# A change to a kernel

A Trainium2 kernel in raw Bass. Each change is traced through the code before it is run; then its result is given, and at the end why.

## The inputs

From the reference program:

~~~python
kernel_name = 'mk_gnn_resnorm_d1_gnn_r8_62d724'
~~~

The reference program's inputs, by name, type and shape:

~~~text
x: float32 [8192, 256]
src: int32 [131072]
dst: int32 [131072]
edge_attr_64: float32 [131072, 64]
L0_gnn_w_e: float32 [64, 256]
L0_gnn_b_e: float32 [256]
L0_gnn_w1: float32 [256, 256]
L0_gnn_b1: float32 [256]
L0_gnn_w2: float32 [256, 256]
L0_gnn_b2: float32 [256]
L0_gnn_bn1_g: float32 [256]
L0_gnn_bn1_b: float32 [256]
L0_gnn_in_w: float32 [768, 256]
L0_gnn_in_b: float32 [768]
L0_gnn_out_w: float32 [256, 256]
L0_gnn_out_b: float32 [256]
L0_gnn_bn2_g: float32 [256]
L0_gnn_bn2_b: float32 [256]
L0_gnn_m_w1: float32 [256, 512]
L0_gnn_m_b1: float32 [512]
L0_gnn_m_w2: float32 [512, 256]
L0_gnn_m_b2: float32 [256]
L0_gnn_bn3_g: float32 [256]
L0_gnn_bn3_b: float32 [256]
~~~

## The kernel

This version passes the check below. Parts that the changes do not touch are left out, as marked.

~~~python
from contextlib import ExitStack
import concourse.bass as bass
from concourse import mybir
fp32 = mybir.dt.float32
i32 = mybir.dt.int32
ALU = mybir.AluOpType
ACT = mybir.ActivationFunctionType
AX = mybir.AxisListType
N, C, E, ED = 8192, 256, 131072, 64
H, NPG = 4, 32
DH = C // H
CC = C // 128
P = 128
TG = 8
GE = TG * P
NG = E // GE
PG = TG // 2
NP = NG * PG
IT = 32
GI = NG // IT
TI = GI * PG // 2
ND = NP // 2
NB = N // IT
NX = 7
NM = 8
NEA = 3
AHEAD = 3
SLACK = 1
BN_SCALE = 1.0 / (1.0 + 1e-5) ** 0.5
LN_EPS = 1e-5
PER = N // NG
SUB = 4
TS = TG // SUB
W = P // SUB
GW = 2 * NPG
FULL = 512
NJ = N // FULL
RB = FULL // P
V_INB, V_B1, V_B2, V_G1, V_A1, V_OB, V_G2, V_A2, V_MB1, V_MB2, V_G3, V_A3 = (
    0, 6, 8, 10, 12, 14, 16, 18, 20, 24, 26, 28)
NV = 30
NXT, NOT = 3, 2
ROWS, LOADED = 2 * P, 16
SP_ROWS, SP_TURNS, SP_LEAD = 8, 242, 9
ACT_ROWS, ACT_CYCLE, ACT_LEAD = 3, 83, 6
SCALE_TURN, FOLD_TURN, BIAS_TURN = 9, 11, 12
HEADS = {"q": (0, 1), "k": (2, 3), "sc": (4, 6), "soft": (5, 7), "v": (8, 9), "av": (11, 13)}
HEADS_EARLY = {"q": (0, 1), "k": (2, 3), "sc": (4, 5), "soft": (5, 6), "v": (7, 8), "av": (9, 10)}
def heads_base(J):
    return max(16 * J - 12, 12 * J)
BLOCKS = [(FULL * J, FULL) for J in range(12)] + [
    (6144 + 256 * n, 256) for n in range(6)] + [(7680 + 128 * n, 128) for n in range(4)]
NODES = {"w1": (0, 1), "B": (3, 5), "z": (4, 6), "m1": (7, 8, 9, 10), "m2": (11, 13),
         "T": (14, 15), "log": (15, 16), "y": (16, 17), "xn": (8, 9), "out": (17, 18)}
NODES_256 = {"w1": (0,), "B": (1,), "z": (2,), "m1": (2, 3), "m2": (4,), "T": (5,), "log": (6,),
             "y": (7,), "xn": (2,), "out": (8,)}
FIRST_256 = {12: 211, 13: 217, 14: 223, 15: 229, 16: 235, 17: 243}
NODES_128 = {
    18: {"w1": (247,), "B": (248,), "z": (249,), "m1": (249,), "m2": (250,), "T": (251,),
         "log": (252,), "y": (253,), "xn": (247,), "out": (254,)},
    19: {"w1": (250,), "B": (251,), "z": (252,), "m1": (252,), "m2": (253,), "T": (254,),
         "log": (255,), "y": (256,), "xn": (), "out": (257,)},
    20: {"w1": (254,), "B": (255,), "z": (256,), "m1": (256,), "m2": (257,), "T": (258,),
         "log": (259,), "y": (260,), "xn": (252,), "out": (261,)},
    21: {"w1": (256,), "B": (257,), "z": (258,), "m1": (258,), "m2": (259,), "T": (260,),
         "log": (260,), "y": (261,), "xn": (), "out": (262,)},
}
LASTB = 21
SUMS = {2 * n + 1: n for n in range(NG)}
TURNS = 264
CHUNKS = {"w1": CC, "B": CC, "m1": 2 * CC, "m2": CC}
def sp_turn(i):
    return 1 + i * SP_TURNS // (SP_ROWS * ROWS)
def act_turn(i):
    return 3 + i // ROWS * ACT_CYCLE + i % ROWS * (ACT_CYCLE - ACT_LEAD - 1) // ROWS
FETCHED = [2 * (sp_turn(ROWS * (n + 1) - 1) + SP_LEAD) + 1 for n in range(SP_ROWS)]
FETCHED += [2 * (act_turn(ROWS * (n + 1) - 1) + ACT_LEAD) for n in range(ACT_ROWS)]
GATHERED = [q for q in range(NP) if q not in FETCHED]
def uses(b, stage):
    w = BLOCKS[b][1]
    if stage == "T":
        return max(1, w // 256)
    return max(1, CHUNKS[stage] * w // FULL)
def before(b, stage):
    return sum(uses(n, stage) for n in range(b))
def chunks(b, stage, use):
    w = BLOCKS[b][1]
    per = CHUNKS[stage] // uses(b, stage)
    return [(per * use + n, slice(n * w, (n + 1) * w)) for n in range(per)]
def nodes_in(turn, stages):
    found = []
    for b in range(len(BLOCKS)):
        if b < 12:
            plan, base = NODES, 16 * b + 19
        elif b < 18:
            plan, base = NODES_256, FIRST_256[b]
        else:
            plan, base = NODES_128[b], 0
        found += [(b, s, n) for s in stages for n, at in enumerate(plan[s]) if base + at == turn]
    return found
def heads_in(turn, stages):
    found = []
    for J in range(NJ):
        plan = HEADS_EARLY if J < 3 else HEADS
        found += [(J, s, n) for s in stages for n, at in enumerate(plan[s])
                  if heads_base(J) + at == turn]
    return found
def covering(first, last):
    return max(b for b, (n0, w) in enumerate(BLOCKS) if n0 < last and n0 + w > first)
def stores_before(unit):
    return sum(2 if 256 * u >= 7680 else 1 for u in range(unit % 2, unit, 2))
class Kept:
    pass
def gnn_layer(nc, t, out):
    k = Kept()
    k.t, k.out = t, out
    k.sum_dram = nc.dram_tensor("sum_dram", (N, C), fp32, kind="Internal").ap()
    k.oT_dram = nc.dram_tensor("oT_dram", (IT, P, CC, NB), fp32, kind="Internal").ap()
    with ExitStack() as ctx:
        def sb(name, shape, dt=fp32):
            return ctx.enter_context(nc.sbuf_tensor(name, shape, dt))
        k.bank = [ctx.enter_context(nc.psum_tensor(f"bank{n}", [P, 512], fp32)) for n in range(8)]
        k.EA, k.G = k.bank[0:4], k.bank[4]
        k.X = k.bank[5:8]
        k.XA, k.XN, k.KB = k.X
# ... lines 126 to 138 left out
        k.iwT, k.owT = sb("iwT", [P, CC, 3 * C]), sb("owT", [P, CC, C])
        k.w1, k.w2 = sb("w1", [P, CC, C]), sb("w2", [P, CC, C])
        k.m1, k.m2 = sb("m1", [P, CC, 2 * C]), sb("m2", [P, 4, C])
# ... lines 142 to 156 left out
        k.oT = sb("oT", [P, NOT, CC, FULL])
        k.h1, k.o = sb("h1", [P, CC, FULL]), sb("o", [P, CC, FULL])
        k.z, k.h2 = sb("z", [P, CC, FULL]), sb("h2", [P, 4, FULL])
        k.xn = sb("xn", [P, 2, 2, C])
# ... lines 161 to 168 left out
def program(nc, k):
    t, EA, G, KB = k.t, k.EA, k.G, k.KB
    aggT, ident, vecT, s12 = k.aggT, k.ident, k.vecT, k.s12
    xg, ea, msg, onehot = k.xg, k.ea, k.msg, k.onehot
    with ExitStack() as ctx:
        def sem(name):
            return ctx.enter_context(nc.semaphore(name))
# ... lines 176 to 197 left out
        s_sc, s_dif, s_exp, s_prob, s_soft = (sem(n) for n in (
            "s_scores", "s_scores_shifted", "s_exp", "s_probs", "s_softmax_chain"))
        s_av, s_oc = sem("s_attention_out"), sem("s_attention_out_copied")
        s_ost = [sem(f"s_oT_stored_{n}") for n in range(NOT)]
        s_p1, s_h1, s_p2, s_o, s_z = (sem(n) for n in ("s_w1_product", "s_h1", "s_w2_product",
                                                       "s_out_made", "s_z"))
        s_p3, s_h2, s_p4, s_yT, s_t = (sem(n) for n in (
            "s_m1_product", "s_h2", "s_m2_product", "s_yT", "s_y_transposed"))
        s_xn = [sem(f"s_x_rows_{n}") for n in range(2)]
        s_r, s_st, s_mv, s_log, s_root, s_rs, s_y = (sem(n) for n in (
            "s_row", "s_stats", "s_variance", "s_log_variance", "s_root", "s_rstd_chain", "s_y"))
        s_out = [sem(f"s_out_stored_{n}") for n in range(2)]
        s_go = sem("s_general_go")
        g = General(sem)
        block = ctx.enter_context(nc.Block())
        x_blocks = t["x"].rearrange("(i b p) c -> i p b c", b=2, p=P)
        def cols(b):
            w = BLOCKS[b][1]
            at = 0 if w == FULL else b % 2 * 256
            return slice(at, at + w)
        def part(b):
            n0, w = BLOCKS[b]
            return n0 // FULL, slice(n0 % FULL, n0 % FULL + w)
        def rows(b, use):
            n0, w = BLOCKS[b]
            first = n0 % 256 // P
            return n0 // 256 + use, slice(first, first + min(w, 256) // P)
        def bank(b, stage):
            if b == LASTB:
                return EA[("w1", "B", "m1", "m2", "T").index(stage) % 4]
            return k.XA if b in (18, 20) else k.XN
        def row_buffer(n):
            return n % 2 if n < SP_ROWS else 2
        def load_rows(n, i, engine):
            at = (n % (P * LOADED // ROWS)) * (ROWS // LOADED) + i // LOADED
            col = n // (P * LOADED // ROWS) * LOADED
            _, of = nc.values_load_multi_w_load_instructions(
                k.of_rows[at:at + 1, col:col + LOADED], engines=(engine,), min_val=0, max_val=N - 1,
                skip_runtime_bounds_check_because="src holds numbers of rows of x")
            return of
        @block.sync
        def _(sp):
            of_row = [()]
            def fetch_row(n, i):
                if n == 0 and i == 0:
                    sp.wait_ge(s_of_rows, 16)
                if n >= 2 and i == 0:
                    sp.wait_ge(s_seed, FETCHED[n - 2] + 1)
                if i % LOADED == 0:
                    of_row[0] = load_rows(n, i, mybir.EngineType.SP)
                two, e = i // P, i % P
                sp.dma_start(k.rows[e:e + 1, row_buffer(n), two * C:(two + 1) * C],
                             t["x"][bass.ds(of_row[0][i % LOADED], 1), :]
                             ).then_inc(s_row[n][two], 16)
            def load_ea(n):
                if n >= NEA:
                    sp.wait_ge(s_prod, 2 * (n - NEA) + 2)
                sp.dma_start(ea[:, n % NEA, :], t["ea"][n, :, :]).then_inc(s_ea[n % NEA], 16)
            def load_xT(J):
                if J >= NXT:
                    last = covering((J - NXT) * FULL, (J - NXT + 1) * FULL)
                    sp.wait_ge(s_o, before(last + 1, "B"))
                for two in range(2):
                    sp.dma_start(k.xT[:, J % NXT, :, two * NB:(two + 1) * NB],
                                 t["xT"][2 * J + two, :, :, :]).then_inc(s_xT[J % NXT], 16)
            def preload(i):
                if i >= 2:
                    sp.wait_ge(s_pre[i % 2], 16 * (i // 2))
                sp.dma_start(aggT[:, :, i * NB:(i + 1) * NB],
                             t["xT"][i, :, :, :]).then_inc(s_pre[i % 2], 16)
# ... lines 268 to 277 left out
            for turn in range(TURNS):
                i, p = turn // TI, turn % TI
                if turn % 2 == 1 and turn // 2 + 2 < NG:
                    load_ea(turn // 2 + 2)
                if p == 3 and i + AHEAD < IT:
                    preload(i + AHEAD)
                if turn in (2, 12):
                    load_xT(1 if turn == 2 else 2)
                if turn % 16 == 13 and NXT <= (turn + 19) // 16 < NJ:
                    load_xT((turn + 19) // 16)
                for J, _, pair in heads_in(turn - 1, ("av",)):
                    sp.wait_ge(s_oc, 2 * J + pair + 1)
                    sp.dma_start(k.oT_dram[2 * J + pair, :, :, :],
                                 k.oT[:, J % NOT, :, pair * NB:(pair + 1) * NB]
                                 ).then_inc(s_ost[J % NOT], 16)
                for b, stage, use in nodes_in(turn, ("out", "xn")):
                    unit, sub = rows(b, use)
                    if stage == "out":
                        row = BLOCKS[b][0] + use * 256
                        count = (sub.stop - sub.start) * P
                        sp.wait_ge(s_y, before(b, "T") + use + 1)
                        sp.dma_start(k.out[row:row + count, :].rearrange("(b p) c -> p b c", p=P),
                                     k.y[:, unit % 2, sub, :]).then_inc(s_out[unit % 2], 16)
                    else:
                        if unit < 2:
                            sp.wait_ge(s_scaled, 1)
                        else:
                            sp.wait_ge(s_out[unit % 2], 16 * stores_before(unit))
                        sp.dma_start(k.xn[:, unit % 2, :, :], x_blocks[unit, :, :, :]
                                     ).then_inc(s_xn[unit % 2], 16)
                for row in range(SP_ROWS * ROWS):
                    if sp_turn(row) == turn:
                        fetch_row(row // ROWS, row % ROWS)
            def stored():
                for n in range(2):
                    sp.wait_ge(s_out[n], 16 * stores_before(IT + n))
                for n in range(NOT):
                    sp.wait_ge(s_ost[n], 16 * (IT // NOT))
            with sp.If(sp.value_load(k.bad_i[0:1, 0:1], min_val=0, max_val=1) > 0):
                stored()
# ... lines 318 to 321 left out
        def _(pool):
# ... lines 323 to 327 left out
            nc.gpsimd.iota(k.iota[:, :], [[1, W]], base=0, channel_multiplier=0,
                           allow_small_or_imprecise_dtypes=True).then_inc(s_ident, 1)
            nc.gpsimd.iota(k.even[:, :], [[1, 1]], base=0, channel_multiplier=PER,
                           allow_small_or_imprecise_dtypes=True).then_inc(s_ident, 1)
            for slot, q in enumerate(GATHERED):
                if slot == 0:
# ... lines 334 to 349 left out
        def _(act):
# ... lines 351 to 355 left out
            act.dma_start(k.gammas[:, :, :], t["gammas"]).then_inc(s_gam, 16)
            act.dma_start(k.owT[:, :, :], t["out_w"]).then_inc(s_ow, 16)
            act.dma_start(k.w1[:, :, :], t["w1"]).then_inc(s_w1, 16)
            act.dma_start(k.w2[:, :, :], t["w2"]).then_inc(s_w2, 16)
            act.dma_start(k.m1[:, :, :], t["m1"]).then_inc(s_m1, 16)
            act.dma_start(k.m2[:, :, :], t["m2"]).then_inc(s_m2, 16)
            of_row = [()]
            def fetch_row(n, i):
                if n == SP_ROWS and i == 0:
                    act.wait_ge(s_of_rows, 16)
                if n > SP_ROWS and i == 0:
                    act.wait_ge(s_seed, FETCHED[n - 1] + 1)
                if i % LOADED == 0:
                    of_row[0] = load_rows(n, i, mybir.EngineType.Activation)
                two, e = i // P, i % P
                act.dma_start(k.rows[e:e + 1, row_buffer(n), two * C:(two + 1) * C],
                              t["x"][bass.ds(of_row[0][i % LOADED], 1), :]
                              ).then_inc(s_row[n][two], 16)
            def message(q):
                act.wait_ge(s_prod, q // 2 + 1)
                nc.scalar.activation(msg[:, q % NM, :], EA[q % 4][:, :], ACT.Relu
                                     ).then_inc(s_msg, 1)
            def copy_agg(n):
                act.wait_ge(s_seg, n + 1)
                nc.scalar.copy(k.agg[:, :], G[:, 0:C]).then_inc(s_agg, 1)
            def attention(J, stage, n):
                X = k.XA
# ... lines 383 to 407 left out
                if stage == "av":
                    act.wait_ge(s_av, 2 * J + n + 1)
                    if J >= NOT and n == 0:
                        act.wait_ge(s_ost[J % NOT], 32 * (J // NOT))
                    nc.scalar.copy(k.oT[:, J % NOT, :, n * NB:(n + 1) * NB],
                                   X[:, :].rearrange("p (c n) -> p c n", c=CC)).then_inc(s_oc, 1)
            def node(b, stage, use):
                at = cols(b)
                if stage == "w1":
                    act.wait_ge(s_p1, before(b, "w1") + use + 1)
                    for c, of in chunks(b, "w1", use):
                        ins = nc.scalar.activation(k.h1[:, c, at], bank(b, "w1")[:, of], ACT.Relu,
                                                   bias=vecT[:, V_B1 + c:V_B1 + c + 1])
                    ins.then_inc(s_h1, 1)
                if stage == "z":
                    act.wait_ge(s_o, before(b, "B") + use + 1)
                    if b == 0 and use == 0:
                        act.wait_ge(s_bias, 1)
                    for c, _ in chunks(b, "B", use):
                        ins = nc.scalar.activation(k.z[:, c, at], k.o[:, c, at], ACT.Identity,
                                                   bias=k.c3[:, c:c + 1], scale=s12[:, 4 + c:5 + c])
                    ins.then_inc(s_z, 1)
                if stage == "m1":
                    act.wait_ge(s_p3, before(b, "m1") + use + 1)
                    for c, of in chunks(b, "m1", use):
                        ins = nc.scalar.activation(k.h2[:, c, at], bank(b, "m1")[:, of], ACT.Relu,
                                                   bias=k.mb1[:, c:c + 1])
                    ins.then_inc(s_h2, 1)
                if stage == "log":
                    v = before(b, "T") + use
                    _, sub = rows(b, use)
                    act.wait_ge(s_mv, v + 1)
                    nc.scalar.activation(k.logv[:, v % 2, sub], k.mv[:, v % 2, sub, 1], ACT.Ln,
                                         bias=k.eps[:, 0:1]).then_inc(s_log, 1)
                    act.wait_ge(s_log, v + 1)
                    nc.scalar.activation(k.root[:, v % 2, sub], k.logv[:, v % 2, sub], ACT.Exp,
                                         scale=-0.5).then_inc(s_root, 1)
# ... lines 445 to 461 left out
        def _(dve):
            made, soft = [0], [0]
            def step_of(ins):
                ins.then_inc(s_own, 1)
                made[0] += 1
            def settle():
                dve.wait_ge(s_own, made[0])
            def soft_of(ins):
                ins.then_inc(s_soft, 1)
                soft[0] += 1
            lo, hi, base, bad, span, off = (k.lohi[:, n, :] for n in range(6))
            even = k.even[:, 0:1].to_broadcast([P, SUB])
            X = k.XN
# ... lines 475 to 513 left out
            def weights(turn):
                if turn == SCALE_TURN:
                    dve.wait_ge(s_gam, 16)
                    dve.wait_ge(s_ow, 16)
                    dve.wait_ge(s_w2, 16)
                    dve.wait_ge(s_m2, 16)
                    for n, (w, blocks) in enumerate(((k.w2, CC), (k.owT, CC), (k.m2, 4))):
                        ins = nc.vector.scalar_tensor_tensor(
                            w[:, :, :], w[:, :, :], BN_SCALE,
                            k.gammas[:, n:n + 1, :].to_broadcast([P, blocks, C]),
                            ALU.mult, ALU.mult)
                    ins.then_inc(s_scaled, 1)
                    dve.wait_ge(s_vec, 16)
                    for n, v in enumerate((V_G1, V_G2, V_G3)):
                        ins = nc.vector.tensor_scalar(s12[:, 2 * n:2 * n + 2], vecT[:, v:v + 2],
                                                      BN_SCALE, None, ALU.mult)
                    step_of(ins)
                if turn == FOLD_TURN:
                    settle()
                    nc.vector.tensor_tensor(s12[:, 6:8], s12[:, 0:2], s12[:, 2:4], ALU.add)
                    nc.vector.tensor_tensor(k.c0[:, :], s12[:, 0:2], vecT[:, V_B2:V_B2 + 2],
                                            ALU.mult)
                    nc.vector.tensor_tensor(k.fold[:, :], s12[:, 2:4], vecT[:, V_OB:V_OB + 2],
                                            ALU.mult)
                    step_of(nc.vector.tensor_tensor(k.c3[:, :], vecT[:, V_A1:V_A1 + 2],
                                                    vecT[:, V_A2:V_A2 + 2], ALU.add))
                    settle()
                    step_of(nc.vector.tensor_tensor(k.c0[:, :], k.c0[:, :], k.fold[:, :], ALU.add))
                    settle()
                    step_of(nc.vector.tensor_tensor(k.c0[:, :], k.c0[:, :], k.c3[:, :], ALU.add))
                    settle()
                    dve.wait_ge(s_fold, 1)
                    nc.vector.tensor_tensor(k.c0[:, :], k.c0[:, :], X[:, 0:2], ALU.add
                                            ).then_inc(s_c0, 1)
                    dve.wait_ge(s_c0, 1)
                    step_of(nc.vector.tensor_tensor(k.c3[:, :], k.c0[:, :],
                                                    vecT[:, V_MB2:V_MB2 + 2], ALU.add))
                    settle()
                    step_of(nc.vector.tensor_tensor(k.c3[:, :], k.c3[:, :], s12[:, 4:6], ALU.mult))
                    settle()
                    nc.vector.tensor_tensor(k.c3[:, :], k.c3[:, :], vecT[:, V_A3:V_A3 + 2],
                                            ALU.add)
                if turn == BIAS_TURN:
                    dve.wait_ge(s_mc, 1)
                    nc.vector.tensor_tensor(k.mb1[:, :], X[:, 4:8], vecT[:, V_MB1:V_MB1 + 4],
                                            ALU.add).then_inc(s_bias, 1)
# ... lines 560 to 578 left out
            def make_onehot(n):
                if n >= 2:
                    dve.wait_ge(s_seg, n - 1)
                nc.vector.tensor_tensor(
                    onehot[:, n % 2, :, :],
                    KB[:, C:C + W].unsqueeze(1).to_broadcast([P, TG, W]),
                    k.rel[:, n, :].unsqueeze(2).to_broadcast([P, TG, W]),
                    ALU.is_equal).then_inc(s_oh, 1)
            def add_agg(n):
# ... lines 588 to 600 left out
                for sub in range(SUB):
# ... lines 602 to 604 left out
                    nc.vector.tensor_tensor(window, sums[:, :, sub * W:(sub + 1) * W], window,
                                            ALU.add
                                            ).then_inc(s_added if sub == SUB - 1 else s_part, 1)
            def attention(J, stage, n):
                quarter = [slice(m * NPG, (m + 1) * NPG) for m in range(P // NPG)]
# ... lines 610 to 624 left out
                if stage == "soft":
# ... lines 626 to 639 left out
                    ins.then_inc(s_prob, 1)
            def node(b, stage, use):
                at = cols(b)
                J, of_slab = part(b)
                if stage == "B":
                    dve.wait_ge(s_p2, before(b, "B") + use + 1)
                    for c, of in chunks(b, "B", use):
                        ins = nc.vector.scalar_tensor_tensor(
                            k.o[:, c, at], k.xT[:, J % NXT, c, of_slab], s12[:, 6 + c:7 + c],
                            bank(b, "B")[:, of], ALU.mult, ALU.add)
                    ins.then_inc(s_o, 1)
                if stage == "m2":
                    dve.wait_ge(s_p4, before(b, "m2") + use + 1)
                    if use == 0:
                        dve.wait_ge(s_z, before(b + 1, "B"))
                    for c, of in chunks(b, "m2", use):
                        ins = nc.vector.tensor_tensor(k.z[:, c, at], bank(b, "m2")[:, of],
                                                      k.z[:, c, at], ALU.add)
                    ins.then_inc(s_yT, 1)
                if stage not in ("T", "y"):
                    return
                unit, sub = rows(b, use)
                v, count = before(b, "T") + use, sub.stop - sub.start
                row = k.y[:, unit % 2, sub, :]
                stats, mv = k.stats[:, v % 2, sub, :], k.mv[:, v % 2, sub, :]
                if stage == "T":
                    dve.wait_ge(s_t, v + 1)
                    dve.wait_ge(s_xn[unit % 2], 16 * (unit // 2 + 1))
                    nc.vector.tensor_tensor(row, bank(b, "T")[:, 0:count * C].rearrange(
                        "p (b c) -> p b c", c=C), row, ALU.add).then_inc(s_r, 1)
                    dve.wait_ge(s_r, v + 1)
                    for n in range(count):
                        ins = nc.vector.bn_stats(stats[:, n, :], row[:, n, :])
                    ins.then_inc(s_st, 1)
                    dve.wait_ge(s_st, v + 1)
                    for n in range(count):
                        ins = nc.vector.bn_aggr(mv[:, n, :], stats[:, n, :])
                    ins.then_inc(s_mv, 1)
                if stage == "y":
                    root, fix, rstd = k.root[:, v % 2, sub], k.fix[:, sub], k.rstd[:, sub]
                    dve.wait_ge(s_root, v + 1)
                    nc.vector.scalar_tensor_tensor(fix, root, -0.5, root, ALU.mult, ALU.mult
                                                   ).then_inc(s_rs, 1)
                    dve.wait_ge(s_rs, 3 * v + 1)
                    nc.vector.scalar_tensor_tensor(fix, mv[:, :, 1], LN_EPS, fix, ALU.add, ALU.mult
                                                   ).then_inc(s_rs, 1)
                    dve.wait_ge(s_rs, 3 * v + 2)
                    nc.vector.scalar_tensor_tensor(rstd, fix, 1.5, root, ALU.add, ALU.mult
                                                   ).then_inc(s_rs, 1)
                    dve.wait_ge(s_rs, 3 * v + 3)
                    for n in range(count):
                        m = sub.start + n
                        ins = nc.vector.tensor_scalar(row[:, n, :], row[:, n, :], mv[:, n, 0:1],
                                                      k.rstd[:, m:m + 1], ALU.subtract, ALU.mult)
                    ins.then_inc(s_y, 1)
# ... lines 695 to 720 left out
        def _(pe):
            def product(to, blocks, stationary, moving, start=True, stop=True, skip=False):
                for c in range(blocks):
                    ins = nc.tensor.matmul(to, stationary(c), moving(c),
                                           start=start and c == 0, stop=stop and c == blocks - 1,
                                           skip_group_check=skip)
                return ins
            X = k.XN
# ... lines 729 to 741 left out
            pe.wait_ge(s_we, 16)
            def products(d):
                n, h = d // 2, d % 2
                if h == 0:
                    pe.wait_ge(s_ea[n % NEA], 16 * (n // NEA + 1))
                pe.wait_ge(s_seed, 2 * d + 2)
                for two in range(2):
                    for pair in range(2):
                        rows = slice(pair * ED, (pair + 1) * ED)
                        at = (2 * h + two) * P
                        ins = nc.tensor.matmul(EA[(2 * d + pair) % 4][:, two * C:(two + 1) * C],
                                               ea[rows, n % NEA, at:at + P], k.we[rows, :],
                                               start=False, stop=True,
                                               skip_group_check=True)
                ins.then_inc(s_prod, 1)
            def sum_group(n):
                pe.wait_ge(s_msg, PG * (n + 1))
                pe.wait_ge(s_oh, n + 1)
                if n:
                    pe.wait_ge(s_added, n)
                for tile in range(TS):
                    for sub in range(SUB):
                        at = sub * TS + tile
                        q, two = PG * n + at // 2, at % 2
                        ins = nc.tensor.matmul(G[sub * W:(sub + 1) * W, 0:C],
                                               onehot[:, n % 2, at, :],
                                               msg[:, q % NM, two * C:(two + 1) * C],
                                               start=tile == 0, stop=tile == TS - 1)
                ins.then_inc(s_seg, 1)
            def transpose_agg(n):
                pe.wait_ge(s_agg, n + 1)
                for c in range(CC):
                    ins = nc.tensor.transpose(G[:, c * P:(c + 1) * P],
                                              k.agg[:, c * P:(c + 1) * P], ident[:, :])
                ins.then_inc(s_aggT, 1)
            def weights(turn):
                if turn == FOLD_TURN:
                    pe.wait_ge(s_scaled, 1)
                    pe.wait_ge(s_vec, 16)
                    pe.wait_ge(s_spread, 1)
                    for b in range(CC):
                        ins = product(X[:, b:b + 1], CC,
                                      lambda c: k.owT[:, c, b * P:(b + 1) * P],
                                      lambda c: vecT[:, V_INB + 4 + c:V_INB + 5 + c])
                    ins.then_inc(s_fold, 1)
                if turn == BIAS_TURN:
                    pe.wait_ge(s_c0, 1)
                    pe.wait_ge(s_m1, 16)
                    for b in range(4):
                        ins = product(X[:, 4 + b:5 + b], CC,
                                      lambda c: k.m1[:, c, b * P:(b + 1) * P],
                                      lambda c: k.c0[:, c:c + 1])
                    ins.then_inc(s_mc, 1)
            def attention(J, stage, n):
                xT, XA = k.xT[:, J % NXT, :, :], k.XA
                if stage in ("q", "k"):
                    m = n if stage == "q" else 2 + n
                    if m == 0:
                        if J == 0:
                            pe.wait_ge(s_in, 16)
                        else:
                            pe.wait_ge(s_oc, 2 * J)
                        pe.wait_ge(s_xT[J % NXT], 32 * (J // NXT + 1))
                    else:
                        pe.wait_ge(s_qkc, 4 * J + m)
                    product(XA[:, :], CC, lambda c: k.iwT[:, c, m * P:(m + 1) * P],
                            lambda c: xT[:, c, :]).then_inc(s_qk, 1)
                if stage == "sc":
                    if n == 0:
# ... lines 811 to 824 left out
                if stage == "v":
# ... lines 826 to 829 left out
                    for b in range(2):
                        r = (2 * n + b) * P
                        ins = product(XA[:, b * C:(b + 1) * C], CC,
                                      lambda c: xT[:, c, r:r + P],
                                      lambda c: k.iwT[:, c, 2 * C:3 * C])
                    ins.then_inc(s_v, 1)
                if stage == "av":
                    if n == 0:
                        pe.wait_ge(s_vc, 2 * J + 2)
                    else:
                        pe.wait_ge(s_oc, 2 * J + 1)
                    pe.wait_ge(s_prob, 2 * J + n + 1)
                    for b in range(2):
                        for h in range(H):
                            at, col = DH * (h % 2), h // 2 * NB + b * P
                            ins = nc.tensor.matmul(XA[at:at + DH, col:col + P],
                                                   k.vn[:, 2 * n + b, h * DH:(h + 1) * DH],
                                                   k.probT[:, n, b * H + h, :],
                                                   start=True, stop=True)
                    ins.then_inc(s_av, 1)
            def node(b, stage, use):
                n0, w = BLOCKS[b]
                at, to = cols(b), bank(b, stage)
                J, of_slab = part(b)
                if stage == "w1":
                    if use:
                        pe.wait_ge(s_h1, before(b, "w1") + use)
                    else:
                        if b == 0:
                            pe.wait_ge(s_w1, 16)
                            pe.wait_ge(s_bias, 1)
                        elif b < 18:
                            pe.wait_ge(s_r, before(b, "T"))
                        elif b == 18:
                            pe.wait_ge(s_oc, 2 * NJ)
                        elif b < LASTB:
                            pe.wait_ge(s_r, before(b - 1, "T"))
                        pe.wait_ge(s_added, min((n0 + w) // PER + SLACK, NG))
                    for c, of in chunks(b, "w1", use):
                        ins = product(to[:, of], CC, lambda a: k.w1[:, a, c * P:(c + 1) * P],
                                      lambda a: aggT[:, a, n0:n0 + w])
                    ins.then_inc(s_p1, 1)
                if stage == "B":
                    early = b == LASTB
                    if use:
                        pe.wait_ge(s_o, before(b, "B") + use)
                    else:
                        pe.wait_ge(s_oc, (n0 + w + NB - 1) // NB)
                    if early:
                        for c, of in chunks(b, "B", use):
                            product(to[:, of], CC, lambda a: k.owT[:, a, c * P:(c + 1) * P],
                                    lambda a: k.oT[:, J % NOT, a, of_slab], start=c == 0,
                                    stop=False, skip=True)
                    if not use:
                        pe.wait_ge(s_h1, before(b + 1, "w1"))
                    for c, of in chunks(b, "B", use):
                        if not early:
                            product(to[:, of], CC, lambda a: k.owT[:, a, c * P:(c + 1) * P],
                                    lambda a: k.oT[:, J % NOT, a, of_slab], stop=False)
                        ins = product(to[:, of], CC, lambda a: k.w2[:, a, c * P:(c + 1) * P],
                                      lambda a: k.h1[:, a, at], start=False, skip=early)
                    ins.then_inc(s_p2, 1)
                if stage == "m1":
                    if use:
                        pe.wait_ge(s_h2, before(b, "m1") + use)
                    else:
                        pe.wait_ge(s_o, before(b + 1, "B"))
                    for c, of in chunks(b, "m1", use):
                        ins = product(to[:, of], CC, lambda a: k.m1[:, a, c * P:(c + 1) * P],
                                      lambda a: k.o[:, a, at])
                    ins.then_inc(s_p3, 1)
                if stage == "m2":
                    if use:
                        pe.wait_ge(s_yT, before(b, "m2") + use)
                    else:
                        pe.wait_ge(s_h2, before(b + 1, "m1"))
                    for c, of in chunks(b, "m2", use):
                        ins = product(to[:, of], 4, lambda a: k.m2[:, a, c * P:(c + 1) * P],
                                      lambda a: k.h2[:, a, at])
                    ins.then_inc(s_p4, 1)
                if stage == "T":
                    if use:
                        pe.wait_ge(s_r, before(b, "T") + use)
                    else:
                        pe.wait_ge(s_yT, before(b + 1, "m2"))
                    for n in range(min(w, 256) // P):
                        row = at.start + use * 256 + n * P
                        for c in range(CC):
                            ins = nc.tensor.transpose(to[:, n * C + c * P:n * C + (c + 1) * P],
                                                      k.z[:, c, row:row + P], ident[:, :])
                    ins.then_inc(s_t, 1)
            for turn in range(TURNS):
                if turn < ND:
                    products(turn)
                if turn - 1 in SUMS:
                    transpose_agg(SUMS[turn - 1])
                weights(turn)
                for J, stage, n in heads_in(turn, ("q", "k", "sc", "v", "av")):
                    attention(J, stage, n)
                for b, stage, use in nodes_in(turn, ("T", "m2", "m1", "B", "w1")):
                    node(b, stage, use)
                if turn in SUMS:
                    sum_group(SUMS[turn])
            with pe.If(pe.value_load(k.bad_i[0:1, 0:1], min_val=0, max_val=1) > 0):
                pe.wait_ge(s_go, 1)
                general_tensor(nc, k, g, pe)
class General:
    TILES, BLOCKS = E // P, N // P
    def __init__(self, sem):
        self.init, self.load, self.x, self.rows, self.store = (sem(n) for n in (
            "s_init", "s_tile_loaded", "s_x_rows_g", "s_sum_rows", "s_rows_stored"))
        self.below, self.we, self.dst, self.T, self.featT, self.prod = (sem(n) for n in (
            "s_below", "s_we_g", "s_dst_cast", "s_tile_transposed", "s_featT", "s_product"))
        self.msg, self.sum, self.new, self.chain, self.free = (sem(n) for n in (
            "s_msg", "s_summed", "s_rows_new", "s_general_chain", "s_tile_free"))
        self.turn, self.block, self.blockT, self.placed, self.wl = (sem(n) for n in (
# ... lines 946 to 951 left out
        self.log, self.root = sem("s_g_log"), sem("s_g_root")
    @staticmethod
    def buffers(k):
        b = Kept()
        rows = k.xg
        b.rows_x, b.rows_s, b.msg = rows[:, 0, 0:C], rows[:, 0, C:2 * C], rows[:, 1, 0:C]
        b.block_rows, b.we = rows[:, 1, C:2 * C], rows[:, 2, 0:C]
        b.same, b.same_low = rows[:, 2, C:C + P], rows[:, 2, C + P:C + 2 * P]
        b.below, b.feat, b.featT = rows[:, 3, 0:P], rows[:, 3, P:P + ED], rows[:, 3, 2 * P:3 * P]
        b.dst_f, b.to_f, b.earlier = (rows[:, 4, n:n + 1] for n in range(3))
        b.src_i, b.dst_i, b.to_i = (k.dst_g[:, n:n + 1] for n in range(3))
        return b
# ... lines 964 to 974 left out
        for to, of in ((b.src_i, t["src"]), (b.dst_i, t["dst"])):
# ... lines 976 to 996 left out
def general_pool(nc, k, g, pool):
# ... lines 998 to 1004 left out
    with pool.Fori(0, g.TILES) as n:
# ... lines 1006 to 1013 left out
        pool.indirect_dma_start(k.sum_dram[:, :], bass.IndirectOffsetOnAxis(b.to_i, 0),
                                b.rows_s, None, bounds_check=N - 1,
                                oob_is_err=False).then_inc(g.store, 16)
        pool.wait_ge(g.store, 16 * n + 16)
        pool.sem_inc(g.free, 1)
def general_scalar(nc, k, g, act):
    b, X = General.buffers(k), k.X
    with act.Fori(0, g.TILES) as n:
        act.wait_ge(g.T, n + 1)
        nc.scalar.copy(b.featT[0:ED, :], k.bank[0][0:ED, 0:P]).then_inc(g.featT, 1)
    with act.Fori(0, IT) as j:
        act.wait_ge(g.p1, j + 1)
# ... lines 1026 to 1040 left out
        nc.scalar.activation(k.logv[:, 0, :], k.mv[:, 0, :, 1], ACT.Ln, bias=k.eps[:, 0:1]
                             ).then_inc(g.log, 1)
        act.wait_ge(g.log, j + 1)
        nc.scalar.activation(k.root[:, 0, :], k.logv[:, 0, :], ACT.Exp, scale=-0.5).then_inc(g.root, 1)
def general_vector(nc, k, g, dve):
    b, X, bank = General.buffers(k), k.X, k.bank
# ... lines 1047 to 1050 left out
    with dve.Fori(0, g.TILES) as n:
# ... lines 1052 to 1060 left out
        dve.wait_ge(g.chain, 4 * n + 2)
        nc.vector.tensor_reduce(b.earlier, b.same_low, AX.X, ALU.max).then_inc(g.chain, 1)
        dve.wait_ge(g.chain, 4 * n + 3)
        nc.vector.scalar_tensor_tensor(b.to_f, b.earlier, float(N), b.dst_f, ALU.mult, ALU.add
# ... lines 1065 to 1068 left out
        dve.wait_ge(g.x, 16 * n + 16)
        nc.vector.tensor_tensor(b.msg, bank[2][:, 0:C], b.rows_x, ALU.add).then_inc(g.msg, 1)
        dve.wait_ge(g.msg, 2 * n + 1)
        nc.vector.tensor_scalar(b.msg, b.msg, 0.0, None, ALU.max).then_inc(g.msg, 1)
        dve.wait_ge(g.sum, n + 1)
        dve.wait_ge(g.rows, 16 * n + 16)
        nc.vector.tensor_tensor(b.rows_s, bank[3][:, 0:C], b.rows_s, ALU.add).then_inc(g.new, 1)
    dve.sem_inc(g.placed, 1)
    with dve.Fori(0, g.BLOCKS) as n:
# ... lines 1078 to 1119 left out
def general_tensor(nc, k, g, pe):
    b, X, bank, ident = General.buffers(k), k.X, k.bank, k.ident
    pe.wait_ge(g.we, 32)
    pe.wait_ge(g.wl, 2)
    with pe.Fori(0, g.TILES) as n:
        pe.wait_ge(g.dst, n + 1)
        nc.tensor.transpose(bank[1][:, 0:P], b.dst_f.to_broadcast([P, P]), ident[:, :])
        nc.tensor.transpose(bank[0][0:ED, 0:P], b.feat, ident[:, :]).then_inc(g.T, 1)
        pe.wait_ge(g.featT, n + 1)
        nc.tensor.matmul(bank[2][:, 0:C], b.featT, b.we, start=True, stop=True
                         ).then_inc(g.prod, 1)
        pe.wait_ge(g.msg, 2 * n + 2)
        nc.tensor.matmul(bank[3][:, 0:C], b.same, b.msg, start=True, stop=True).then_inc(g.sum, 1)
    with pe.Fori(0, g.BLOCKS) as n:
        pe.wait_ge(g.block, 16 * n + 16)
        pe.wait_ge(g.placed, n + 1)
        for c in range(CC):
            ins = nc.tensor.transpose(bank[0][:, c * P:(c + 1) * P],
                                      b.block_rows[:, c * P:(c + 1) * P], ident[:, :])
        ins.then_inc(g.blockT, 1)
    def product(to, blocks, stationary, moving, start=True, stop=True):
        for c in range(blocks):
            ins = nc.tensor.matmul(to, stationary(c), moving(c), start=start and c == 0,
                                   stop=stop and c == blocks - 1)
        return ins
    pe.wait_ge(g.placed, g.BLOCKS + 1)
    with pe.Fori(0, IT) as j:
        pe.wait_ge(g.nl, 48 * j + 48)
        pe.sem_inc(g.turn, 1)
        for n in range(CC):
            ins = product(X[2][:, n * NB:(n + 1) * NB], CC,
                          lambda c: k.w1[:, c, n * P:(n + 1) * P],
                          lambda c: k.aggT[:, c, bass.ds(j * NB, NB)])
        ins.then_inc(g.p1, 1)
        pe.wait_ge(g.h1, j + 1)
        pe.sem_inc(g.turn, 1)
        for n in range(CC):
            to = X[1][:, n * NB:(n + 1) * NB]
            product(to, CC, lambda c: k.owT[:, c, n * P:(n + 1) * P],
                    lambda c: k.oT[:, 0, c, 0:NB], stop=False)
            ins = product(to, CC, lambda c: k.w2[:, c, n * P:(n + 1) * P],
                          lambda c: k.h1[:, c, 0:NB], start=False)
        ins.then_inc(g.p2, 1)
        pe.wait_ge(g.o, j + 1)
        pe.sem_inc(g.turn, 1)
        for n in range(4):
            ins = product(X[n // 2][:, n % 2 * NB:(n % 2 + 1) * NB], CC,
                          lambda c: k.m1[:, c, n * P:(n + 1) * P], lambda c: k.o[:, c, 0:NB])
        ins.then_inc(g.p3, 1)
        pe.wait_ge(g.h2, j + 1)
        pe.wait_ge(g.z, j + 1)
        pe.sem_inc(g.turn, 1)
        for n in range(2):
            row = slice(n * P, (n + 1) * P)
            to = X[2][:, n * C:(n + 1) * C]
            product(to, 4, lambda c: k.h2[:, c, row], lambda c: k.m2[:, c, :], stop=False)
            for c in range(CC):
                ins = nc.tensor.matmul(to[:, c * P:(c + 1) * P], k.z[:, c, row], ident[:, :],
                                       start=False, stop=c == CC - 1)
        ins.then_inc(g.p4, 1)
def kernel(**inputs):
# ... lines 1181 to 1184 left out
    def w(name):
        return np.asarray(inputs["L0_gnn_" + name])
    def by_row(a):
        return a.reshape(-1, P, a.shape[-1]).transpose(1, 0, 2)
# ... lines 1189 to 1211 left out
    for name, a in laid.items():
        a = np.ascontiguousarray(a)
        arrays[f"in_{name}_dram"] = a
        t[name] = nc.dram_tensor(f"in_{name}_dram", a.shape, _mybir.dt.from_np(a.dtype),
                                 kind="ExternalInput").ap()
    out = nc.dram_tensor("out_0_dram", (N, C), fp32, kind="ExternalOutput").ap()
# ... lines 1218 to 1221 left out
~~~

## The check

Each version is built for the chip and then run in the instruction-level simulator with its race detector on. The run must end, and the outputs must be finite and agree with the reference within bounds. A version can fail by a data race, a semaphore race, a deadlock, NaN or inf, wrong values, a read of memory that it has not written, or a refusal by the build. The simulator fills memory that was never written with NaN and refuses most reads of bytes that still belong to an earlier tile. The race detector takes semaphore waits and drains, with what follows from them, as order. Queue order serves between TensorE's matmuls and transposes, except in the row-tile case below; on another engine it does not order a compute instruction's write after an earlier compute instruction's read, whatever the distance. It also counts as data races, when nothing orders them, two engines on one PSUM bank and 32-partition quadrant, reads included; two matmuls from different row tiles of one tiling mode into one bank and quadrant; and two Pool instructions in which different Q7 cores both read or both write the same 16 partitions, the cores being counted from each operand's start partition. A wait on an engine's compute instruction covers its earlier compute instructions. Most reads of SBUF or PSUM bytes last written under another tensor's name are refused, padding included.

## Change 1, to the kernel above

~~~diff
--- before.py
+++ after.py
@@ -49,25 +49,31 @@
 def heads_base(J):
     return max(16 * J - 12, 12 * J)
 BLOCKS = [(FULL * J, FULL) for J in range(12)] + [
-    (6144 + 256 * n, 256) for n in range(6)] + [(7680 + 128 * n, 128) for n in range(4)]
+    (6144 + 256 * n, 256) for n in range(6)] + [(7680, 128), (7808, 128)] + [
+    (7936 + 64 * n, 64) for n in range(4)]
 NODES = {"w1": (0, 1), "B": (3, 5), "z": (4, 6), "m1": (7, 8, 9, 10), "m2": (11, 13),
          "T": (14, 15), "log": (15, 16), "y": (16, 17), "xn": (8, 9), "out": (17, 18)}
 NODES_256 = {"w1": (0,), "B": (1,), "z": (2,), "m1": (2, 3), "m2": (4,), "T": (5,), "log": (6,),
              "y": (7,), "xn": (2,), "out": (8,)}
 FIRST_256 = {12: 211, 13: 217, 14: 223, 15: 229, 16: 235, 17: 243}
-NODES_128 = {
+NODES_LAST = {
     18: {"w1": (247,), "B": (248,), "z": (249,), "m1": (249,), "m2": (250,), "T": (251,),
          "log": (252,), "y": (253,), "xn": (247,), "out": (254,)},
     19: {"w1": (250,), "B": (251,), "z": (252,), "m1": (252,), "m2": (253,), "T": (254,),
-         "log": (255,), "y": (256,), "xn": (), "out": (257,)},
-    20: {"w1": (254,), "B": (255,), "z": (256,), "m1": (256,), "m2": (257,), "T": (258,),
-         "log": (259,), "y": (260,), "xn": (252,), "out": (261,)},
-    21: {"w1": (256,), "B": (257,), "z": (258,), "m1": (258,), "m2": (259,), "T": (260,),
-         "log": (260,), "y": (261,), "xn": (), "out": (262,)},
+         "log": (256,), "y": (257,), "xn": (), "out": (258,)},
+    20: {"w1": (252,), "B": (253,), "z": (254,), "m1": (256,), "m2": (257,), "T": (),
+         "log": (), "y": (), "xn": (252,), "out": ()},
+    21: {"w1": (255,), "B": (255,), "z": (256,), "m1": (259,), "m2": (259,), "T": (261,),
+         "log": (262,), "y": (264,), "xn": (), "out": (265,)},
+    22: {"w1": (257,), "B": (258,), "z": (258,), "m1": (259,), "m2": (260,), "T": (),
+         "log": (), "y": (), "xn": (), "out": ()},
+    23: {"w1": (257,), "B": (258,), "z": (258,), "m1": (259,), "m2": (262,), "T": (263,),
+         "log": (264,), "y": (265,), "xn": (), "out": (266,)},
 }
-LASTB = 21
+LAST_TURN = 254
+AFTER = 22
 SUMS = {2 * n + 1: n for n in range(NG)}
-TURNS = 264
+TURNS = 268
 CHUNKS = {"w1": CC, "B": CC, "m1": 2 * CC, "m2": CC}
 def sp_turn(i):
     return 1 + i * SP_TURNS // (SP_ROWS * ROWS)
@@ -79,14 +85,15 @@
 def uses(b, stage):
     w = BLOCKS[b][1]
     if stage == "T":
-        return max(1, w // 256)
+        return 0 if b in (20, 22) else max(1, w // 256)
     return max(1, CHUNKS[stage] * w // FULL)
 def before(b, stage):
     return sum(uses(n, stage) for n in range(b))
 def chunks(b, stage, use):
     w = BLOCKS[b][1]
     per = CHUNKS[stage] // uses(b, stage)
-    return [(per * use + n, slice(n * w, (n + 1) * w)) for n in range(per)]
+    first = 256 if b == AFTER + 1 and stage != "B" else 0
+    return [(per * use + n, slice(first + n * w, first + (n + 1) * w)) for n in range(per)]
 def nodes_in(turn, stages):
     found = []
     for b in range(len(BLOCKS)):
@@ -95,7 +102,7 @@
         elif b < 18:
             plan, base = NODES_256, FIRST_256[b]
         else:
-            plan, base = NODES_128[b], 0
+            plan, base = NODES_LAST[b], 0
         found += [(b, s, n) for s in stages for n, at in enumerate(plan[s]) if base + at == turn]
     return found
 def heads_in(turn, stages):
@@ -214,6 +221,8 @@
         def cols(b):
             w = BLOCKS[b][1]
             at = 0 if w == FULL else b % 2 * 256
+            if b >= 20:
+                at = (b - 20) // 2 * 256 + b % 2 * 64
             return slice(at, at + w)
         def part(b):
             n0, w = BLOCKS[b]
@@ -221,11 +230,11 @@
         def rows(b, use):
             n0, w = BLOCKS[b]
             first = n0 % 256 // P
-            return n0 // 256 + use, slice(first, first + min(w, 256) // P)
+            return n0 // 256 + use, slice(first, first + max(min(w, 256), P) // P)
         def bank(b, stage):
-            if b == LASTB:
+            if b >= AFTER and (b, stage) != (AFTER + 1, "B"):
                 return EA[("w1", "B", "m1", "m2", "T").index(stage) % 4]
-            return k.XA if b in (18, 20) else k.XN
+            return k.XA if b in (18, 20, AFTER + 1) else k.XN
         def row_buffer(n):
             return n % 2 if n < SP_ROWS else 2
         def load_rows(n, i, engine):
@@ -293,7 +302,7 @@
                 for b, stage, use in nodes_in(turn, ("out", "xn")):
                     unit, sub = rows(b, use)
                     if stage == "out":
-                        row = BLOCKS[b][0] + use * 256
+                        row = BLOCKS[b][0] // P * P + use * 256
                         count = (sub.stop - sub.start) * P
                         sp.wait_ge(s_y, before(b, "T") + use + 1)
                         sp.dma_start(k.out[row:row + count, :].rearrange("(b p) c -> p b c", p=P),
@@ -849,7 +858,7 @@
                     ins.then_inc(s_av, 1)
             def node(b, stage, use):
                 n0, w = BLOCKS[b]
-                at, to = cols(b), bank(b, stage)
+                at, to = cols(b), bank(b, "B" if stage == "A" else stage)
                 J, of_slab = part(b)
                 if stage == "w1":
                     if use:
@@ -862,25 +871,28 @@
                             pe.wait_ge(s_r, before(b, "T"))
                         elif b == 18:
                             pe.wait_ge(s_oc, 2 * NJ)
-                        elif b < LASTB:
+                        elif b < AFTER:
                             pe.wait_ge(s_r, before(b - 1, "T"))
                         pe.wait_ge(s_added, min((n0 + w) // PER + SLACK, NG))
                     for c, of in chunks(b, "w1", use):
                         ins = product(to[:, of], CC, lambda a: k.w1[:, a, c * P:(c + 1) * P],
                                       lambda a: aggT[:, a, n0:n0 + w])
                     ins.then_inc(s_p1, 1)
+                if stage == "A":
+                    pe.wait_ge(s_oc, 2 * NJ)
+                    if b == AFTER + 1:
+                        pe.wait_ge(s_yT, before(21, "m2"))
+                    for c, of in chunks(b, "B", use):
+                        product(bank(b, "B")[:, of], CC,
+                                lambda a: k.owT[:, a, c * P:(c + 1) * P],
+                                lambda a: k.oT[:, J % NOT, a, of_slab], start=c == 0,
+                                stop=False, skip=True)
                 if stage == "B":
-                    early = b == LASTB
+                    early = b >= AFTER
                     if use:
                         pe.wait_ge(s_o, before(b, "B") + use)
                     else:
                         pe.wait_ge(s_oc, (n0 + w + NB - 1) // NB)
-                    if early:
-                        for c, of in chunks(b, "B", use):
-                            product(to[:, of], CC, lambda a: k.owT[:, a, c * P:(c + 1) * P],
-                                    lambda a: k.oT[:, J % NOT, a, of_slab], start=c == 0,
-                                    stop=False, skip=True)
-                    if not use:
                         pe.wait_ge(s_h1, before(b + 1, "w1"))
                     for c, of in chunks(b, "B", use):
                         if not early:
@@ -912,15 +924,14 @@
                         pe.wait_ge(s_r, before(b, "T") + use)
                     else:
                         pe.wait_ge(s_yT, before(b + 1, "m2"))
-                    for n in range(min(w, 256) // P):
-                        row = at.start + use * 256 + n * P
+                    for n in range(max(min(w, 256), P) // P):
+                        row = at.start // P * P + use * 256 + n * P
                         for c in range(CC):
                             ins = nc.tensor.transpose(to[:, n * C + c * P:n * C + (c + 1) * P],
                                                       k.z[:, c, row:row + P], ident[:, :])
                     ins.then_inc(s_t, 1)
-            for turn in range(TURNS):
-                if turn < ND:
-                    products(turn)
+            for turn in range(LAST_TURN):
+                products(turn)
                 if turn - 1 in SUMS:
                     transpose_agg(SUMS[turn - 1])
                 weights(turn)
@@ -930,6 +941,30 @@
                     node(b, stage, use)
                 if turn in SUMS:
                     sum_group(SUMS[turn])
+            products(ND - 2)
+            transpose_agg(NG - 2)
+            node(19, "T", 0)
+            products(ND - 1)
+            node(20, "m1", 0)
+            node(21, "w1", 0)
+            sum_group(NG - 1)
+            node(21, "B", 0)
+            transpose_agg(NG - 1)
+            node(20, "m2", 0)
+            node(22, "A", 0)
+            node(22, "w1", 0)
+            node(23, "w1", 0)
+            node(23, "A", 0)
+            node(22, "B", 0)
+            node(23, "B", 0)
+            node(21, "m1", 0)
+            node(22, "m1", 0)
+            node(23, "m1", 0)
+            node(21, "m2", 0)
+            node(22, "m2", 0)
+            node(21, "T", 0)
+            node(23, "m2", 0)
+            node(23, "T", 0)
             with pe.If(pe.value_load(k.bad_i[0:1, 0:1], min_val=0, max_val=1) > 0):
                 pe.wait_ge(s_go, 1)
                 general_tensor(nc, k, g, pe)
~~~

### Trace

1. Hunks in order.
- `BLOCKS`, `NODES_LAST`: blocks 20 to 23 are 64 nodes wide (7936, 8000, 8064, 8128); new turns; `AFTER = 22`, `TURNS = 268`, `LAST_TURN = 254`.
- `uses`: "T" counts 0 for blocks 20 and 22. `chunks`: block 23 starts at PSUM column 256 except for "B".
- `cols`: 20→0:64, 21→64:128, 22→256:320, 23→320:384.
- `rows`: at least one sub row. `bank`: 22 and 23 use `EA[...]`, 23's "B" uses XA; 20 uses XA, 21 XN.
- SP "out": row rounded down to 128.
- PE: new stage "A" (waits `s_oc`, `s_yT`), "B" split, "T" rows rounded.
- PE loop ends at turn 253, followed by a hand-written tail.

2. Counts. Let B18 = `before(18, ·)` per stage. Blocks 18 to 23 have one use of w1, B, m1 and m2 (`max(1, 4*64//512)` = 1). With T18 = `before(18,"T")` = 24+6 = 30, v is 30 for block 18, 31 for 19, 32 for 21 and 33 for 23. `rows` gives unit 31, sub 0:1 for 20/21 and sub 1:2 for 22/23. Block 21 stores row 8000//128·128 = 7936, block 23 stores 8064. `stores_before` still counts two stores for units 30 and 31. The counts agree.

3. Order of increments. PE issues w1 for 18 (247), 19 (250), 20 (252), then 21, 22, 23; B for 18, 19, 20 (253), 21, 22, 23; m1 and m2 as 20, 21, 22, 23; T as 19, 21, 23. ACT and DVE go by turn, blocks ascending: "z" 254, 256, 258, 258; "m1" 256, 259 ×3; DVE "m2" 257, 259, 260, 262. Each counter rises in block order. `products(254)`, `products(255)`, `sum_group(127)` and `transpose_agg(126)`, `(127)` are all kept.

4. Deadlock in the tail? The ACT and DVE turn loops are left out, so the stage order inside one turn cannot be confirmed. Across turns: `node(22,"w1")` waits `s_added >= min(8128//64+1,128)` = 128, after `transpose_agg(127)` on PE. `node(21,"w1")` needs 8064//64+1 = 127, from `transpose_agg(126)`, issued earlier. `node(23,"A")` waits `before(21,"m2")`, the DVE m2 of block 20 at 257, which needs PE `node(20,"m2")`, issued earlier. DVE 259 m2(21), 260 m2(22), 261 T(21), 262 m2(23), 263 T(23) match the PE order. No cycle shows in the printed lines.

5. XA. Block 20's w1 waits `s_r >= before(19,"T")` = 31, the DVE read of T(18) in XA. Block 20's B, m1, m2 follow `s_h1`, `s_o`, `s_h2`. `node(23,"A")` follows the DVE read of m2(20) through `s_yT`. DVE B(23) reads after `s_p2`. This bank is chained.

6. XN. Block 21's w1 waits `s_r >= before(20,"T")` = 32, the DVE read of T(19). B(21) waits `s_h1`, m1(21) waits `s_o >= before(22,"B")`, m2(21) waits `s_h2`, T(21) waits `s_yT >= before(22,"m2")`. Each write follows the last read.

7. EA[1], stage "A" of block 22. The last edge users of EA are `message(508..511)`; `sum_group(127)` waits `s_msg >= 512` earlier on PE, which closes that. Accumulation: c=0 has `start=True` and clears the bank's bits, c=1 with `start=False` overwrites columns 64:128, and w2 adds. This is the first idiom that the Trainium skill's page "PSUM — Partial Sum Buffer" lists as working: first_mm only on the first matmul in the bank, with disjoint columns.

8. EA[0], stage "w1" for 22 and 23. Index 0 gives EA[0] for both blocks.
- `node(22,"w1")` writes `EA[0][:, 0:64]` and `[:, 64:128]` on 128 partitions, then `ins.then_inc(s_p1, 1)`.
- ACT: `act.wait_ge(s_p1, before(22,"w1") + 1)`, then reads `bank(22,"w1")[:, of]`.
- `node(23,"w1")` comes next on PE. With `use` = 0, b = 23 fails `b == 0`, `b < 18`, `b == 18` and `b < AFTER`. Its only wait is `s_added >= 128`, which block 22 had already met. It writes `EA[0][:, 256:320]` and `[:, 320:384]`.
- Is the ACT read of block 22 ordered with these matmuls? It is not before them: PE first waits on it with `s_h1 >= before(23,"w1")` in `node(22,"B")`, two calls later. It is not after them: ACT waits only for block 22's increment, attached to the last matmul of block 22, which covers earlier instructions only. An earlier ACT wait on a later PE event is not possible either, since the ACT stages before w1(22) in turn 257 rest on `node(20,"m1")` and older work.
- The columns are disjoint, but the Trainium skill's page "PSUM — Partial Sum Buffer" states that two engines on one bank and quadrant collide even at different addresses. The check counts this as a data race. A TensorE write and a ScalarE read on EA[0], all four quadrants, are unordered.

9. EA[2], stage "m1". `node(22,"m1")` writes columns 0:256 and increments `s_p3`; ACT then reads them. `node(23,"m1")` waits only `s_o >= before(24,"B")`, a DVE event at turn 258, and writes 256:512. No `s_h2` wait lies between the two. The same conflict recurs.

10. EA[3], stage "m2". `node(21,"T")` waits `s_yT >= before(22,"m2")`, which covers block 21 only. `node(23,"m2")` waits `s_h2` and writes columns 256:384 while DVE m2(22) may be reading 0:128. This is a third conflict. T(23) in EA[0] waits `s_yT >= before(24,"m2")`, downstream of `s_h1`, and is safe.

11. SBUF columns. Block 20 uses 0:64, last used by block 18. PE waited `s_r >= 31` before w1(20), so the h1, o and z accesses of block 20 follow T(18). Block 22 uses 256:320, last used by 19; PE waited `s_r >= 32` at w1(21), earlier in its stream. T(21) reads z 0:128 and T(23) reads z 256:384, each after both DVE m2 writes in `s_yT` order. `logv`, `root` and `mv` alternate slots 0 and 1 with v = 32, 33 and use different subs.

12. Legality. Moving width 64, outputs within one bank and 128×128 transposes raise no build rule. No new buffer or semaphore is allocated.

13. Weighing. The EA[0] conflict of step 8 lacks an ordering on every schedule and comes at turn 257, before those of steps 9 and 10. A deadlock through the unprinted in-turn order is only possible and shows in no printed line. The forecast is a data race, reported as a PSUM bank conflict between the ScalarE read of block 22's w1 result and the w1 matmuls of block 23.

Verdict before the run: it fails with a data race (chance of passing: 5 in 100).

### Result

The version failed with a data race.

~~~text
PsumBankConflict: PSUM bank conflict (core 0): Activation READ(bank0) and the earlier PE WRITE(bank0) both use PSUM bank 0, partitions 0-31, and nothing orders them: the earlier instruction is PE instruction #3841 and engine Activation is only synchronized with PE instructions through #3837.
Prior Instruction I-39141 :  PE Matmult out=[dt.float32@bank0_set+320:[[512, 128], [1, 64]]] in=[dt.float32@aggT_set+16320:[[16384, 128], [1, 64]], dt.float32@w1_set+384:[[512, 128], [1, 128]]] start_tensor_calc=False stop_tensor_calc=True tile_size=(128, 128) tile_position=(0, 0)  update:S[s_w1_product]++1
Current Instruction I-26012 : ACT Activation wait:S[s_w1_product]>=35 out=[dt.float32@h1_set+256:[[1024, 128], [1, 64]]] in=[dt.float32@bank0_set:[[512, 128], [1, 64]], dt.float32@vecT_set+6:[[30, 128], [1, 1]], 1, 0] func=ActivationFunctionType.Relu 
~~~

## Trying a fix

Step 8 found it. The matmul on `bank0_set+320` from `aggT_set+16320` is block 23's last w1 matmul, #3841; the Activation read waits `s_w1_product>=35`, block 22's count, and so knows PE only through #3837. Steps 9 and 10 name the m1 and m2 twins, mended too.

~~~diff
--- before.py
+++ after.py
@@ -874,4 +874,6 @@
                         elif b < AFTER:
                             pe.wait_ge(s_r, before(b - 1, "T"))
+                        elif b == AFTER + 1:
+                            pe.wait_ge(s_h1, before(b, "w1"))
                         pe.wait_ge(s_added, min((n0 + w) // PER + SLACK, NG))
                     for c, of in chunks(b, "w1", use):
@@ -907,4 +909,6 @@
                     else:
                         pe.wait_ge(s_o, before(b + 1, "B"))
+                        if b == AFTER + 1:
+                            pe.wait_ge(s_h2, before(b, "m1"))
                     for c, of in chunks(b, "m1", use):
                         ins = product(to[:, of], CC, lambda a: k.m1[:, a, c * P:(c + 1) * P],
@@ -916,4 +920,6 @@
                     else:
                         pe.wait_ge(s_h2, before(b + 1, "m1"))
+                        if b == AFTER + 1:
+                            pe.wait_ge(s_yT, before(b, "m2"))
                     for c, of in chunks(b, "m2", use):
                         ins = product(to[:, of], 4, lambda a: k.m2[:, a, c * P:(c + 1) * P],
~~~

Each added wait puts block 23's first write to EA[0], EA[2] or EA[3] after block 22's last read there. The readers need only PE work issued earlier, so no cycle appears, and the tail keeps its order. PE already reached #3841, so the `s_added` waits are met. A later fault hidden by this stop, in T or the stores, or from the unprinted in-turn order, is the remaining risk; the printed counts agree. Chance of passing: 86 in 100.

The patched version passed the check.

The pass confirms that the three waits together satisfy the check; each was not tried alone, and the patched version was not run on a chip. The patch cures the fault by ordering each write after the read. It gives up the overlap of block 23's w1, m1 and m2 matmuls with the reads of block 22's results. Another place to mend is `bank`, which could give block 23 banks of its own. The in-turn order of the left-out loops stayed a stated risk.

## Why change 1 failed

The deciding rule is that two engines on one PSUM bank and quadrant need an order between them. The Trainium skill's page "PSUM — Partial Sum Buffer" includes disjoint columns in it, and says that a collision raises `PSUM_COLLISION` with mostly wrong reads. A chip would be harmed whenever the two overlap. In the earlier kernel only block 21 (`LASTB`) used `EA[0]` for node stages, so no second block wrote beside the read.

The trace in hindsight. Step 8 decided it and named the reported pair. One remark in step 8 is false: the earlier ACT stages do not rest only on `node(20,"m1")` and older work, since "z" of block 21 in turn 256 waits, through `s_o` and `s_p2`, on `node(21, "B", 0)`, which PE issues later. That call still precedes `node(22, "w1", 0)`, so the step's conclusion stands.

Step 4 rested on the left-out ACT and DVE turn loops, as did step 8's remark on earlier ACT stages and step 3's in-turn order. The patched version keeps the same order of calls in the PE tail and the same turns, and its run ended, which settles the deadlock doubt for the simulator. The conflicts of steps 9 and 10 were never reported by a run, since the failing run stopped at the first one; the patched version still shares those banks, but orders their uses.

To carry over. When a change packs two blocks' matmul outputs into one PSUM bank at different columns, check that the second block's matmuls wait for the other engine's read of the first, or that the reader waits for both. Disjoint columns in one bank and quadrant give no protection.
